# A change to a kernel

A Trainium2 kernel in raw Bass. Each change is traced through the code before it is run; then its result is given, and at the end why.

## The inputs

The reference program's inputs, by name, type and shape:

~~~text
L0_attn_x: float32 [4, 1024, 256]
L0_attn_Wq: float32 [256, 256]
L0_attn_Wk: float32 [256, 256]
L0_attn_Wv: float32 [256, 256]
L0_attn_Wg: float32 [256, 16]
L0_attn_bg: float32 [16]
L0_attn_Wo: float32 [256, 256]
L0_attn_bo: float32 [256]
L0_ffn_gate_w: float32 [8, 256]
L0_ffn_w_gate: float32 [8, 256, 176]
L0_ffn_w_up: float32 [8, 256, 176]
L0_ffn_w_down: float32 [8, 176, 256]
L0_ffn_shgate_w: float32 [256]
L0_ffn_shw_gate: float32 [256, 352]
L0_ffn_shw_up: float32 [256, 352]
L0_ffn_shw_down: float32 [352, 256]
~~~

## The kernel

This version passes the check below. Parts that the changes do not touch are left out, as marked.

~~~python
import concourse.bass as bass
from concourse import mybir
from collections import namedtuple
from contextlib import ExitStack
import numpy as np
F32 = mybir.dt.float32
F32R = mybir.dt.float32r
U32 = mybir.dt.uint32
I32 = mybir.dt.int32
BF16 = mybir.dt.bfloat16
ALU = mybir.AluOpType
ACT = mybir.ActivationFunctionType
AX = mybir.AxisListType
B, L, D = 4, 1024, 256
# ... lines 15 to 20 left out
NT = B * L // P
NG = NT // GT
# ... lines 23 to 29 left out
SLOTS = 2 * NT + E - 1
# ... lines 31 to 50 left out
C_OWN = C_TOK + NT
# ... lines 52 to 54 left out
def constants():
# ... lines 56 to 72 left out
    c[:, C_TOK:C_TOK + NT] = 2 * (np.arange(NT)[None, :] * P + p[:, None]) + 0.5
# ... lines 74 to 96 left out
EARLY = (("l", 31), ("e", 32), ("l", 32), ("e", 33), ("l", 33))
AHEAD = 2
# ... lines 99 to 108 left out
class Plan:
    def __init__(self):
# ... lines 111 to 115 left out
        self.units, self.units_by, self.halved = 0, {}, []
        self.pending, self.unit_key, self.rs, self.xn_last = [], [], {}, {}
# ... lines 118 to 128 left out
    def add(self, name, *a):
        self.steps.append((name, a))
# ... lines 131 to 145 left out
        before = self.norms[r][4]
        assert before is None or before[0] != "gu" or before in self.at, before
        self.take(("xt", r, k), self.small(r, f"xt{k}"))
        self.add("xt", r, k)
        if self.norms[r][0] != "R":
            self.add("xt_low", r, k)
        elif k == KD - 1:
            self.add("turned_store", r)
    def rout(self, r):
        self.take(("rout", r), self.small(r, "rout"))
        self.add("rout", r)
    def logit(self, r):
        self.take(("logit", r), self.small(r, "logit"))
        self.add("logit", r)
    def rank(self, r):
        self.take(("rank", r), self.small(r, "rank"))
        self.add("rank", r)
    def scale(self, r, half):
        self.add("scale", r, half)
        self.scaled.append((r, half))
    def before(self, f, g):
        r = getr(self.rs, (f, g))
        slot = SLOT_OF[f][g]
        return [lambda: (r.append(self.norm("F", g, f, slot, ("gu", f, g, 1, 2))), self.add("stats", r[0])),
                lambda: self.scale(r[0], 0), lambda: self.scale(r[0], 1)]
    def later(self, g):
        r = getr(self.rs, (1, g))
        return ([lambda: (r.append(self.norm("R", g, 1, None, None)), self.add("stats", r[0])),
                 lambda: self.scale(r[0], 0), lambda: self.scale(r[0], 1)] + self.route(1, g))
    def again(self, g):
        return [lambda: self.back(g), lambda: self.add("turned_split", g)]
    def back(self, g):
        slot = SLOT_OF[1][g]
        self.backs[g] = slot, self.slot_last.get(slot), sum(x[0] == slot for x in self.backs.values())
        self.slot_last[slot] = ("gu", 1, g, 1, 2)
        self.add("turned_back", g)
    def route(self, f, g):
        r = getr(self.rs, (f, g))
        return ([lambda: self.xt(r[0], 0), lambda: self.xt(r[0], 1), lambda: self.rout(r[0]), lambda: self.logit(r[0]),
                 lambda: (self.add("top", r[0]), self.add("weights", r[0])), lambda: self.add("members", r[0]),
                 lambda: self.rank(r[0]), lambda: self.add("place", r[0])]
                + [lambda q=q: [self.add("scatter", r[0], *x, self.downs(f, x)) for x in q] for q in self.rows(f)])
    def rows(self, f):
        each = [(c, k) for c in range(GT) for k in range(2)]
        return [[x] for x in each] if f == 0 else [each[i:i + 2] for i in range(0, len(each), 2)]
    def downs(self, f, x):
        if self.phase == "attend":
            return 0
        return self.units - len(self.pending) + (1 if f == 0 else (2 * x[0] + x[1]) * 2 // 3)
    def shared(self, f, g):
        return [lambda hf=hf, j=j: self.unit(f, g, hf, j) for hf in range(2) for j in range(3)]
    def unit(self, f, g, hf, j):
        m = self.units
        self.units += 1
        if self.pending:
            self.hidden(self.pending[-1])
        self.take(("gu", f, g, hf, j), "GU")
        self.add("gate_up", f, g, SLOT_OF[f][g], hf, j, m)
        self.unit_key.append(("gu", f, g, hf, j))
        if len(self.pending) == LAG:
            self.down()
# ... lines 207 to 213 stand in the diff
        self.hidden(self.pending[0])
        f, g, hf, j, m = self.pending.pop(0)
        if j == 0:
            self.take(("py", f, g, hf), "PY")
        self.add("down", f, g, hf, j, m)
        if j == 2:
            self.add("shared_add", f, g, hf, m)
    def flush(self):
        while self.pending:
            self.down()
    def flow(self, f, done):
        steps = []
        for g in range(NG):
            todo = list(zip((-6, 3, 5, 9, 9.5, 14, 16.5, 17, 17.5, 21.5, 24.5, *(25 + 1.25 * i for i in range(2 * GT))), self.before(f, g) + self.route(f, g)))
            if g == 1:
                todo[0] = (-.3, todo[0][1])
            steps += [(10 * g + at, s) for at, s in todo[done.get(g, 0):]]
        return steps
    def weave(self, *lists):
        for _, s in sorted(sum(lists, []), key=lambda x: x[0]):
            s()
    def count(self, f):
        self.take(("count", f))
        self.add("count", f)
        self.add("slots", f, 0)
    def slots(self, f, part):
        self.add("slots", f, part)
    def table(self, f, between):
        self.count(f)
        between[0]()
        self.slots(f, 1)
        self.slots(f, 2)
        for s in between[1:]:
            s()
        self.flush()
    def experts(self, f):
        self.phase = "experts"
        self.units_by[f] = self.units
        self.add("expert_start", f)
        for j in range(XGD):
            self.add("fetch", f, j)
        self.xg(f, 0)
        self.xg(f, 1)
        for j in range(SLOTS + 3):
            if j < SLOTS:
                self.take(("g", f, j), "G")
                self.add("expert_up", f, j)
            if 0 <= j - 1 < SLOTS:
                self.take(("ht", f, j - 1))
                self.add("expert_turn", f, j - 1)
            if 0 <= j - 2 < SLOTS:
                self.take(("y", f, j - 2))
                self.add("expert_down", f, j - 2)
            if f == 1 and j == 4:
                self.end_back[0][0]()
            if f == 0 and j in WP_AT:
                self.add("split", NP - KD + WP_AT.index(j))
            if j + 2 < SLOTS:
                self.xg(f, j + 2)
            if j + XGD < SLOTS:
                self.add("fetch", f, j + XGD)
    def xg(self, f, j):
        self.take(("xg", f, j))
        self.add("expert_x", f, j)
    def stage(self):
        def prepare(k):
            self.add("split", k)
            if k + 2 < NP:
                self.add("load", k + 2)
                self.add("rows", k + 2)
        self.add("load", 0)
        self.add("load", 1)
        self.add("rows", 0)
        self.add("rows", 1)
        units = [s for g in range(6) for s in self.shared(0, g)]
        head = 31
        self.weave(self.flow(0, {}), [(2.9, lambda: prepare(0)), (8, lambda: prepare(1)), (8.5, lambda: self.add("gates"))],
                   [(14 + 4.9 * (k - 2), lambda k=k: prepare(k)) for k in range(2, NP - KD)],
                   [(12.5 + 2.9 * u, s) for u, s in enumerate(units[:head])])
        self.table(0, units[head:])
        self.experts(0)
        self.phase = "feed"
# ... lines 296 to 304 stand in the diff
        rest = units[head:]
        for k, s in zip((3, 7), self.end_back[1]):
            rest.insert(k, s)
        ready_now = [g for g in range(NG) if 6 * (g + 1) <= head]
        for groups in (SUMS_FIRST, ready_now, [g for g in range(NG) if g not in ready_now and g not in SUMS_FIRST]):
            for k in range(2):
                for g in groups:
                    self.add("sum", 1, g, k)
        for g in (*ready_now, SUMS_FIRST[0], *(g for g in range(NG) if g not in ready_now and g not in SUMS_FIRST), *SUMS_FIRST[1:]):
            for hf in range(2):
                self.add("store", g, hf)
        for s in rest:
            s()
        self.flush()
    def attention(self, fill):
        begin, early, late, end = {}, {}, {}, {}
        def put(where, tick, step):
            where.setdefault(tick, []).append(step)
        self.add("attend_start")
        for k in (1, 3, 4):
            self.slot_last[k] = ("wo", NT - 1)
        for i in range(NT):
            put(early, i - 11, lambda i=i: (i < GT and self.add("combine", i), self.add("tile_sum", i // GT, i % GT)))
            put(late, i - 11, lambda i=i: self.add("tile_mean", i // GT, i % GT))
            put(early, i - 10, lambda i=i: self.add("tile_variance", i // GT, i % GT))
        for g in range(NG):
            r = []
            first = 4 * g
            slot = A_SLOT[g % 2]
            put(late, first - 7, lambda g=g, r=r, slot=slot: (r.append(self.norm("A", g, 0, slot, ("v", 4 * g + 3))), self.add("stats", r[0])))
            put(end, first - 6, lambda r=r: (self.scale(r[0], 0), self.scale(r[0], 1)))
            for k in range(KD):
                put(late, first - 5 + k, lambda r=r, k=k: (self.take(("xt", r[0], k)), self.add("xt", r[0], k)))
                put(early, first - 4 + k, lambda r=r, k=k: self.add("xt_low", r[0], k))
            put(late, first - 3, lambda r=r, g=g: self.beta(r[0], g))
            put(late, first - 2, lambda g=g: self.decay(g))
            put(end, first - 3, lambda g=g: self.add("beta_tanh", g))
            put(early, first - 2, lambda g=g: self.add("beta_decay", g))
            put(begin if g < NG - 1 else late, first - 1 - g // (NG - 1), lambda g=g: self.add("decay_copy", g))
        for g in range(1, NG):
            put(late, 4 * g - 16, lambda g=g: self.add("sum", 0, g, 0))
            put(late, 4 * g - 14, lambda g=g: self.add("sum", 0, g, 1))
        for i in range(NT):
            if i < GT:
                put(late, i - 12, lambda i=i: self.add("collect", i))
            put(late, i - 2, lambda i=i: self.add("bias", i))
        for i in range(NT):
            put(late, i + 2, lambda i=i: self.add("row_mean", i // GT, i % GT))
            put(end, i + 2, lambda i=i: self.add("row_variance", i // GT, i % GT))
        for g in range(NG - 1):
            t, steps = 4 * g, self.later(g)
            where = ((early, 6), (end, 6), (early, 7), (early, 8), (early, 8), (early, 9), (late, 9), (early, 10), (late, 10), (early, 11), (late, 11),
                     (late, 11), (late, 12), (late, 13 if g < NG - 4 else 12), (late, 14 if g < NG - 4 else 13))
            if g == NG - 2:
                where = ((late, 5), (end, 5), (early, 6), (late, 6), (late, 6), (early, 7), (late, 7), (late, 7), (early, 8), (late, 8), (end, 8))
            for (w, k), s in zip(where, steps):
# ... lines 361 to 367 stand in the diff
        for (w, k), s in zip(((end, 29), (late, 31)), again[1]):
            put(w, k, s)
        self.end = [((0, 2.1, 2.2, 2.3), self.later(NG - 2)[11:]), ((-1, 2, 2.05, 6.7, 6.8, 9, 10, 10.1, 10.5, 13.5, 13.7, 14, 14.1, 14.2, 14.3), self.later(NG - 1))]
        self.end += [(at, again[g]) for g, at in ((2, (1, 5)), (3, (1.2, 12)), (4, (5, 24)), (7, (14,)), (5, (17.5, 30)))]
        self.end_back = again[6][:1], again[6][1:] + again[7][1:]
        fill = list(fill)
        for n in range(-12, NT + 2):
            if n == -3:
                self.flush()
            if n == -2:
                assert not fill
                self.phase = "attend"
            for _ in range(FILL.get(n, 0)):
                fill.pop(0)()
            self.chunk(n, begin.get(n, []), early.get(n, []), late.get(n, []), end.get(n, []))
    def beta(self, r, g):
        self.take(("beta", g))
        self.add("beta", r, g)
    def decay(self, g):
        self.take(("decay", g))
        self.add("decay", g)
    def chunk(self, n, begin, early, late, end):
        here, new, turn = 0 <= n < NT, 0 <= n + AHEAD < NT, 0 <= n + 1 < NT
        if here:
            self.at["scores", n] = tuple(self.uses[:4])
            self.add("scores", n)
        if turn:
            self.add("phi", n + 1)
        for s in begin:
            s()
        if here:
            self.add("mask", n, 0)
        if new:
            self.take(("qk", n + AHEAD), "QK")
            self.take(("v", n + AHEAD), "V")
            self.add("proj", n + AHEAD)
        if here:
            self.add("mask", n, 1)
            self.take(("o", n), "O")
            self.add("carry", n, 0)
        if 0 <= n - 2 < NT:
            self.take(("wo_turn", n - 2), "W")
            self.add("wo_turn", n - 2)
        if turn:
            self.take(("turn", n + 1), "V")
            self.add("turn", n + 1)
        if here:
            self.add("carry", n, 1)
        for s in early:
            s()
        if here:
            self.add("values", n, 0)
            if n % CB != CB - 1:
                self.take(("ds", n), "D")
                self.add("state", n)
        if 0 <= n - 1 < NT:
            self.take(("back", n - 1), "B")
            self.add("back", n - 1)
            self.add("attend", n - 1)
        if 0 <= n - 2 < NT:
            self.take(("wo", n - 2), "R")
# ... lines 429 to 432 left out
        if new:
            self.add("phi_exp", n + AHEAD)
# ... lines 435 to 438 left out
        if new:
            self.add("scale_v", n + AHEAD)
        for s in end:
            s()
def mix(first, second, between):
    n, m = len(first), len(second)
    done = 0
    for k, s in enumerate(first):
# ... lines 447 to 452 left out
def run(plan, parts):
    for name, a in plan.steps:
        if name in parts:
            parts[name](*a)
def build(nc, x_d, wq_d, wk_d, wv_d, wg_d, bg_d, wo_d, bo_d, gw_d, eg_d, eu_d, ed_d, sgw_d, sg_d, su_d, sd_d, c_d, pad_d, xs_d, y_d, xt_d, out_d):
    plan = Plan()
    at, units, norms = plan.at, plan.unit_key, [Norm(*n) for n in plan.norms]
    ctx = ExitStack()
    with ctx:
# ... lines 462 to 465 left out
        X = sb("X", [P, NT, D])
# ... lines 467 to 494 left out
        RSR = sb("RSR", [P, NT])
        NBR = sb("NBR", [P, NT])
# ... lines 497 to 501 left out
        SGC = sb("SGC", [P, NT])
        POSU = sb("POSU", [P, 2, NT], U32)
# ... lines 504 to 620 left out
        s_th, s_dn, s_sd = sem("gate_silu"), sem("down_done"), sem("down_loaded")
# ... lines 622 to 643 left out
            if u.n > 0:
                eng.wait_ge(s_free[u.bank], u.n)
            return PS[u.bank]
        def ready(eng, key):
            u = at[key]
            eng.wait_ge(s_full[u.bank], u.full + 1)
            return PS[u.bank]
        def taken(eng, key):
            u = at[key]
            eng.wait_ge(s_free[u.bank], u.n + 1)
        def full(key):
            return s_full[at[key].bank]
        def free(key):
            return s_free[at[key].bank]
        def shaped(ap, like):
            s = like.shape
            if len(s) == 2:
                return ap
            if len(s) == 3:
                return ap.rearrange("p (a b) -> p a b", a=s[1])
            return ap.rearrange("p (a b c) -> p a b c", a=s[1], b=s[2])
        pieces = []
        for w, m in enumerate((sg_d, su_d)):
            pieces.append(([(P, 0, 2 * HS, 2, m.rearrange("(k p) h -> p k h", p=P))], [(P, 0, 2 * HS, SGU, w)]))
        for e in range(E):
            ld = [(P, 0, 4 * HE, -1 - w, m[e].rearrange("(k p) h -> p k h", p=P)) for w, m in enumerate((eg_d, eu_d))]
            pieces.append((ld, [(P, 0, 4 * HE, EGU, 3 + e)]))
        for e in range(E):
            ld = [(P, 0, D, 0, ed_d[e, 0:P, :]), (REST, D, 2 * D, 0, ed_d[e, P:HE, :])]
            pieces.append((ld, [(P, 0, D, ED, 20 + e), (REST, D, 2 * D, ER, 40 + e)]))
        for k in range(KD):
            ld = [(P, w * D, w * D + m.shape[1], 0, m[k * P:(k + 1) * P, :]) for w, m in enumerate((wq_d, wk_d, wv_d))]
            pieces.append((ld, [(P, 0, QKV, WP, 60 + k)]))
        assert len(pieces) == NP
        def targets(W, which):
            if which < 2:
                return [w[:, which].rearrange("p k n -> p (k n)") for w in W]
            if which < 20:
                return [w[:, which - 3].rearrange("p k n -> p (k n)") for w in W]
            if which < 40:
                return [w[:, which - 20] for w in W]
            if which < 60:
                return [W[a:a + REST, which - 40] for a in (0, DUP)]
            return [w[:, which - 60, :] for w in W]
        splits = [len(c) for _, c in pieces]
        staged = [0, 0]
        arrive = []
        for k, (ld, _) in enumerate(pieces):
            staged[k % 2] += 16 * len(ld)
            arrive.append(staged[k % 2])
        def high_by(k):
            return sum(splits[:k])
        def low_by(k):
            return sum(splits[k % 2:k + 1:2])
        def stored(r, k):
            return 16 * GT * sum(n.kind in "FR" and n.xn == k for n in norms[:r])
        def f_end(f):
            return 1 + max(i for i, n in enumerate(norms) if n.kind in "FR" and n.f == f)
        norm_f = {n.g: i for i, n in enumerate(norms) if n.kind == "F"}
        norm_a = {n.g: i for i, n in enumerate(norms) if n.kind == "A"}
        def routed(r):
# ... lines 705 to 711 stand in the diff
            return [a[0] for name, a in plan.steps if name == "turned_split"].index(g)
        def states(n):
            return n - n // CB
        def sums(f, g):
            return 16 * (f + (g > 0))
        def y_stores(f, k):
            per = len(range(k, SLOTS, YSD))
            return 16 * per * (f + 1)
        @block.sync
        def _(sp):
            for c in range(GT):
                sp.dma_start(X[:, c:c + 1, :], xt_view[:, c:c + 1, :]).then_inc(s_first[c], 16)
            sp.dma_start(CN[:, 0:C_FIRST], c_d[:, 0:C_FIRST]).then_inc(s_const, 16)
            def load(k):
                if k >= 2:
                    sp.wait_ge(s_wlo[k % 2], low_by(k - 2))
                stage = STG[k % 2]
                for rows, a, b, t, src in pieces[k][0]:
                    dst = stage[0:rows, a:b]
                    if t > 0:
                        dst = dst.rearrange("p (t n) -> p t n", t=t)
                    if t < 0:
                        dst = dst.rearrange("p (k w n) -> p k w n", k=KD, w=2)[:, :, -1 - t, :]
                    sp.dma_start(dst, src).then_inc(s_stage[k % 2], 16)
            def rows(k):
                g = k + 1
                if g < NG:
                    sp.dma_start(X[:, g * GT:(g + 1) * GT, :], xt_view[:, g * GT:(g + 1) * GT, :]).then_inc(s_x[g], 16)
                if k == 0:
                    sp.dma_start(SD[:, 0:2, :], sd_d[0:2 * P, :].rearrange("(t p) d -> p t d", p=P)).then_inc(s_sd, 16)
                    sp.dma_start(SD[0:HJ[2], 2, :], sd_d[2 * P:HS, :]).then_inc(s_sd, 16)
                if k == 2:
                    sp.dma_start(xs_d[E * ROWS:E * ROWS + P, :].rearrange("(a b) d -> a (b d)", a=16), pad_d[E].rearrange("(a b) d -> a (b d)", a=16)).then_inc(s_padw, 16)
                if k == 1:
                    sp.dma_start(CN[:, C_FIRST:C_ALL], c_d[:, C_FIRST:C_ALL]).then_inc(s_tables, 16)
                if k == NP - 1:
                    sp.dma_start(BO[:, :], bo_d.rearrange("(a n) -> a n", a=1).broadcast_to([P, D])).then_inc(s_bo, 16)
                    sp.dma_start(WO[:, :, :], wo_d.rearrange("(k p) n -> p k n", p=P)).then_inc(s_wo, 16)
            def slots(f, part):
                if part > 0:
                    return
                sp.wait_ge(s_padr, f + 1)
                _, ends = nc.values_load_multi_w_load_instructions(PADI[0:1, 0:E], engines=[mybir.EngineType.SP], min_val=0, max_val=E * ROWS - P,
                                                                   skip_runtime_bounds_check_because="rows that were counted")
                for e, row in enumerate(ends):
                    sp.dma_start(xs_d[bass.ds(row, P), :].rearrange("(a b) d -> a (b d)", a=16), pad_d[e].rearrange("(a b) d -> a (b d)", a=16)).then_inc(s_padw, 16)
            def fetch(f, j):
                if j == 0:
                    for k in range(len(XN)):
                        for h in range(2):
                            if stored(f_end(f), k) > 0:
                                sp.wait_ge(s_sct[k][h], stored(f_end(f), k))
                    sp.wait_ge(s_padw, 16 * (E * (f + 1) + 1))
                    sp.wait_ge(s_eid, f + 1)
                if j >= XGD:
                    ready(sp, ("xg", f, j - XGD))
                    sp.wait_ge(s_dest, f * SLOTS + j - XGD + 1)
                row = sp.value_load(ROWI[0:1, j:j + 1], min_val=0, max_val=E * ROWS)
                sp.dma_start(XG[j % XGD], xs_d[bass.ds(row, P), :]).then_inc(s_fetch[j % XGD], 16)
            def collect(i):
                if i == 0:
# ... lines 773 to 782 left out
            def turned_back(g):
                slot, last, _ = plan.backs[g]
# ... lines 785 to 798 left out
            run(plan, {"load": load, "rows": rows, "slots": slots, "fetch": fetch, "collect": collect, "turned_store": turned_store, "turned_back": turned_back, "store": store})
            sp.wait_ge(s_store, 32 * NG)
        @block.gpsimd
        def _(pool):
# ... lines 803 to 851 left out
            def scatter(r, c, k, downs):
                n = norms[r]
                i = n.g * GT + c
                if downs > 0:
                    pool.wait_ge(s_dn, downs)
                pool.indirect_dma_start(out=xs_d, out_offset=bass.IndirectOffsetOnAxis(ap=POSU[:, k, i:i + 1], axis=0),
                                        in_=XN[n.xn][:, c, :], in_offset=None).then_inc(s_sct[n.xn][c // 2], 16)
            def expert_start(f):
# ... lines 860 to 863 left out
                pool.wait_ge(s_dn, plan.units_by[f])
# ... lines 865 to 909 left out
            run(plan, {"gates": gates, "stats": stats, "bias": bias, "place": place, "scatter": scatter, "expert_start": expert_start, "expert_down": expert_down, "sum": sum_, "attend_start": attend_start,
                       "proj": proj, "scale_v": scale_v, "state": state})
        @block.scalar
        def _(act):
# ... lines 914 to 957 left out
            def turned_split(g):
                slot, _, q = plan.backs[g]
# ... lines 960 to 1007 left out
            def gate_up(f, g, slot, hf, j, m):
                h = HJ[j]
                t = ready(act, ("gu", f, g, hf, j))
                if m >= 2:
                    taken(act, units[m - 2])
                a(TH[f][m % 2][0:h, :], t[0:h, 0:HALF], ACT.Silu).then_inc(s_th, 1)
            def down_split():
                ready(act, ("v", NT - 1))
                a(SDS[0][:, 0:2, :], SD[:, 0:2, :], ACT.Copy)
                a(SDS[0][0:HJ[2], 2, :], SD[0:HJ[2], 2, :], ACT.Copy).then_inc(s_sdh, 1)
            def hidden(j, m):
                taken(act, units[m])
                if m - 3 >= first_unit:
                    act.wait_ge(s_dn, m - 2)
                a(HUS[0][m % 3][0:HJ[j], :], HU[1][m % 3][0:HJ[j], :], ACT.Copy).then_inc(s_huh, 1)
            def expert_x(f, j):
                t = ready(act, ("xg", f, j))
                if j == 0:
                    act.wait_ge(s_dn, plan.units_by[f])
# ... lines 1027 to 1096 left out
            run(plan, {"split": split, "down_split": down_split, "hidden": hidden, "turned_split": turned_split, "scale": scale, "xt": xt, "rout": rout, "logit": logit, "weights": weights, "tile_sum": tile_sum, "tile_mean": tile_mean, "tile_variance": tile_variance, "row_mean": row_mean, "row_variance": row_variance, "gate_up": gate_up, "state": state, "expert_x": expert_x, "expert_up": expert_up,
# ... lines 1098 to 1100 left out
        def _(dve):
# ... lines 1102 to 1109 left out
            def split(k):
                stage = STG[k % 2]
                for i, (rows, a, b, W, which) in enumerate(pieces[k][1]):
                    hi, lo = targets(W, which)
                    dve.wait_ge(s_whi, high_by(k) + i + 1)
                    v.tensor_tensor(lo, stage[0:rows, a:b], hi.bitcast(F32), ALU.subtract).then_inc(s_wlo[k % 2], 1)
            def stats(r):
                n = norms[r]
                if n.kind != "F":
                    return
                settle()
                if n.g > 0:
                    dve.wait_ge(s_x[n.g], 16)
                for c in range(GT):
                    if r == 0:
                        dve.wait_ge(s_first[c], 16)
                    v.bn_stats(ST[:, c, :], X[:, n.g * GT + c, :])
                settle()
                for c in range(GT):
                    v.bn_aggr(MV[:, c, :], ST[:, c, :])
                settle()
                if r >= 2:
                    dve.wait_ge(s_rstd, r - 1)
                v.tensor_scalar(NM[:, n.g % 2, :], MV[:, :, 0], -1.0, None, ALU.mult)
                v.tensor_scalar(VE[:, n.g % 2, :], MV[:, :, 1], LN_EPS, None, ALU.add).then_inc(s_var, 1)
            def xt_low(r, k):
                n = norms[r]
                dve.wait_ge(s_xh, highs(r) * KD + k + 1)
                t = PS[at["xt", r, k].bank]
                v.tensor_tensor(XT[n.slot][1][:, k, :], t[:, :], XT[n.slot][0][:, k, :].bitcast(F32), ALU.subtract).then_inc(free(("xt", r, k)), 1)
            def turned_split(g):
                slot = plan.backs[g][0]
                dve.wait_ge(s_bh, split_by(g) + 1)
                v.tensor_tensor(XT[slot][1].rearrange("p k n -> p (k n)"), XTP[slot], XT[slot][0].bitcast(F32).rearrange("p k n -> p (k n)"),
                                ALU.subtract).then_inc(s_bl, 1)
            def top(r):
                n = norms[r]
                taken(dve, ("logit", r))
                if r == 0:
                    dve.wait_ge(s_const, 16)
                for c in range(GT):
                    v.max(TOP[:, c, :], LG[:, c, 0:E])
                settle()
                v.tensor_tensor(GAP[:, :], TOP[:, :, 1], TOP[:, :, 0], ALU.subtract).then_inc(s_gap, 1)
                for c in range(GT):
                    v.max_index(IDX[:, c, :], TOP[:, c, :], LG[:, c, 0:E])
            def members(r):
                n = norms[r]
                v.tensor_copy(MEMB[:, :, 0], CN[:, C_BASE:C_BASE + E] if n.g == 0 else RUN[:, :, GT])
                settle()
                v.tensor_copy(TOPI[:, :, :].rearrange("p k c -> p c k"), IDX[:, :, 0:2])
                v.tensor_copy(XN[n.xn][:, :, D + 1], IDX[:, :, 0])
                settle()
                v.tensor_tensor(HOT, bc(bc(iota[:, 0:E], 1, GT), 1, 2), bc(TOPI[:, :, :], 3, E), ALU.is_equal)
                settle()
                v.tensor_tensor(MEMB[:, :, 1:GT + 1].rearrange("p e t -> p t e"), HOT[:, 0], HOT[:, 1], ALU.add)
                settle()
                v.tensor_tensor_scan(RUN.rearrange("p e t -> p (e t)"), CN[:, C_RESET:C_BASE], MEMB.rearrange("p e t -> p (e t)"), 0.0,
                                     ALU.mult, ALU.add).then_inc(s_hot, 1)
            def gate_up(f, g, slot, hf, j, m):
                h = HJ[j]
                t = PS[at["gu", f, g, hf, j].bank]
                dve.wait_ge(s_th, m + 1)
                if m >= 3:
                    dve.wait_ge(s_dn, m - 2)
# ... lines 1175 to 1180 stand in the diff
                dve.wait_ge(s_huh, m - first_unit + 1)
                v.tensor_tensor(HUS[1][m % 3][0:HJ[j], :], HU[1][m % 3][0:HJ[j], :], HUS[0][m % 3][0:HJ[j], :].bitcast(F32), ALU.subtract).then_inc(s_hul, 1)
            def shared_add(f, g, hf, m):
                i = g * GT + 2 * hf
                dve.wait_ge(s_dn, m + 1)
                t = PS[at["py", f, g, hf].bank]
                if f == 1 and g in SUMS_FIRST and hf == 0:
                    dve.wait_ge(s_sum[1][g], sums(1, g))
                if hf == 0:
                    dve.wait_ge(s_sgc, f * NG + g + 1)
                settle()
                for c in range(2):
                    last = v.scalar_tensor_tensor(X[:, i + c, :], t[:, c * D:(c + 1) * D], SGC[:, i + c:i + c + 1], X[:, i + c, :], ALU.mult, ALU.add)
                last.then_inc(free(("py", f, g, hf)), 1)
            def place(r):
                n = norms[r]
                tiles = slice(n.g * GT, (n.g + 1) * GT)
                t = ready(dve, ("rank", r))[:, 0:GT * E].rearrange("p (e t) -> p t e", e=E)
                v.tensor_tensor(TMP, HOT, bc(t, 1, 2), ALU.mult).then_inc(free(("rank", r)), 1)
                settle()
                v.tensor_reduce(POS[:, :, :], TMP, AX.X, ALU.add)
                settle()
                v.tensor_copy(POSU[:, :, tiles], POS[:, :, :]).then_inc(s_pos, 1)
            def slots(f, part):
                if part == 1:
                    spread()
                elif part == 2:
                    lines()
                if part > 0:
                    return
                t = ready(dve, ("count", f))
                v.tensor_scalar(PADI[:, :], t[0:1, 0:E], 1.0, None, ALU.add)
                v.tensor_tensor(CNT, t[:, 0:E], CN[:, C_ROW:C_ROW + E], ALU.subtract).then_inc(free(("count", f)), 1)
                settle()
                v.tensor_scalar(TILES, CNT, 63.5, 1.0 / P, ALU.add, ALU.mult)
                settle()
                v.tensor_scalar(TILES, TILES, ROUND, -ROUND, ALU.add, ALU.add).then_inc(s_padr, 1)
                settle()
                v.tensor_tensor_scan(CUM, TILES, TILES, 0.0, ALU.add, ALU.max)
                settle()
                v.tensor_tensor(SHIFT, CUM, TILES, ALU.subtract)
                v.tensor_scalar(UNUSED, iota[:, 0:SLOTS], CUM[:, E - 1:E], None, ALU.is_ge)
                settle()
                v.scalar_tensor_tensor(OFFS[:, :], iota[:, 0:SLOTS], 2.0 * P, UNUSED, ALU.mult, ALU.mult)
                v.scalar_tensor_tensor(SHIFT, iota[:, 0:E], float(ROWS // P), SHIFT, ALU.mult, ALU.subtract)
            def spread():
                settle()
                v.tensor_tensor(CMPE, bc(iota[:, 0:SLOTS], 2, E - 1), bc(CUM[:, 0:E - 1], 1, SLOTS), ALU.is_ge)
                v.tensor_tensor(DIFF, SHIFT[:, 1:E], SHIFT[:, 0:E - 1], ALU.subtract)
                settle()
                v.tensor_reduce(EIDB[:, :], CMPE, AX.X, ALU.add)
                settle()
                v.tensor_copy(EID[:, :], EIDB[0:1, :])
            def lines():
                settle()
                v.tensor_tensor(CMPE[0:1], CMPE[0:1], bc(DIFF[0:1], 1, SLOTS), ALU.mult)
                settle()
                v.tensor_reduce(LINE, CMPE[0:1], AX.X, ALU.add)
                settle()
                v.scalar_tensor_tensor(LINE, LINE, SHIFT[0:1, 0:1], iota[0:1, 0:SLOTS], ALU.add, ALU.add)
                settle()
                v.scalar_tensor_tensor(LINE, UNUSED[0:1], float(E * ROWS), LINE, ALU.mult, ALU.add)
# ... lines 1243 to 1330 left out
            run(plan, {"split": split, "down_split": down_split, "hidden": hidden, "turned_split": turned_split, "stats": stats, "xt_low": xt_low, "top": top, "members": members, "gate_up": gate_up,
                       "shared_add": shared_add, "place": place, "slots": slots, "expert_x": expert_x, "expert_up": expert_up,
                       "expert_turn": expert_turn, "combine": combine,  "attend_start": attend_start, "beta_decay": beta_decay, "decay_copy": decay_copy, "proj": proj,
                       "phi": phi, "mask": mask, "attend": attend, "wo_add": wo_add})
        @block.tensor
        def _(pe):
            mm = nc.tensor.matmul
            PASSES = ((0, 0), (0, 1), (1, 0))
            def split_done(k):
                pe.wait_ge(s_wlo[k % 2], low_by(k))
            def xt(r, k):
                t = fresh(pe, ("xt", r, k))
                if k == 0:
                    pe.wait_ge(s_xn, r + 1)
                for c in range(GT):
                    last = nc.tensor.transpose(t[:, c * P:(c + 1) * P], XN[norms[r].xn][:, c, k * P:(k + 1) * P], ident)
                last.then_inc(full(("xt", r, k)), 1)
            def rout(r):
                n = norms[r]
                t = fresh(pe, ("rout", r))
                for k in range(KD):
                    if n.kind == "F":
                        pe.wait_ge(s_xh, highs(r) * KD + k + 1)
                    else:
                        taken(pe, ("xt", r, k))
                if r == 0:
                    pe.wait_ge(s_small, 64)
                xt = XTR if n.kind == "R" else XTF
                for k in range(KD):
                    for c in range(GT):
                        last = mm(t[CG * c:CG * (c + 1), 0:P], WR[:, k, :], xt[:, k, c * P:(c + 1) * P],
                                  start=k == 0, stop=k == KD - 1, skip_group_check=True)
                last.then_inc(full(("rout", r)), 1)
            def logit(r):
                t = fresh(pe, ("logit", r))
                taken(pe, ("rout", r))
                nc.tensor.transpose(t[:, 0:P], LT, ident).then_inc(full(("logit", r)), 1)
            def gate_up(f, g, slot, hf, j, m):
                h = HJ[j]
                key = ("gu", f, g, hf, j)
                t = fresh(pe, key)
                if m == 0:
                    split_done(0)
                if hf == 0 and j == 0:
                    if f == 1:
                        pe.wait_ge(s_bl, split_by(g) + 1)
                    else:
                        for k in range(KD):
                            taken(pe, ("xt", norm_f[g], k))
                for w in range(2):
                    if m == 0 and w == 1:
                        split_done(1)
                    i = 0
                    for k in range(KD):
                        for a, b in PASSES:
                            last = mm(t[0:h, w * HALF:(w + 1) * HALF], SGU[b][:, w, k, j * P:j * P + h],
                                      XT[slot][a][:, k, hf * HALF:(hf + 1) * HALF], start=i == 0, stop=i == 3 * KD - 1, skip_group_check=True)
                            i += 1
                last.then_inc(full(key), 1)
            def down(f, g, hf, j, m):
                h = HJ[j]
                t = PS[at["py", f, g, hf].bank]
                if j == 0:
# ... lines 1394 to 1400 stand in the diff
                    for c in range(2):
                        for i, (a, b) in enumerate(PASSES):
                            last = mm(t[:, c * D:(c + 1) * D], HUS[a][m % 3][0:h, c * P:(c + 1) * P], SDS[b][0:h, j, :],
                                      start=j == 0 and c == 0 and i == 0, stop=j == 2 and i == len(PASSES) - 1, skip_group_check=True)
                    last.then_inc(s_dn, 1)
                    return
                taken(pe, units[m])
                for c in range(2):
                    last = mm(t[:, c * D:(c + 1) * D], HU[f][m % 3][0:h, c * P:(c + 1) * P], SD[0:h, j, :],
                              start=j == 0 and c == 0, stop=j == 2, skip_group_check=True)
                last.then_inc(s_dn, 1)
            def rank(r):
                t = fresh(pe, ("rank", r))
                n = norms[r]
                if r == 0:
                    pe.wait_ge(s_tables, 16)
                pe.wait_ge(s_hot, routed(r) + 1)
                mm(t[:, 0:GT * E], causal, MEMB[:, :, 1:GT + 1], start=True, stop=False, skip_group_check=True)
                mm(t[:, 0:GT * E], ones, RUN[:, :, 0:GT], start=False, stop=True, skip_group_check=True).then_inc(full(("rank", r)), 1)
            def count(f):
                t = fresh(pe, ("count", f))
                mm(t[:, 0:E], ones, RUN[:, :, GT], start=True, stop=True).then_inc(full(("count", f)), 1)
            def expert_x(f, j):
                t = fresh(pe, ("xg", f, j))
                pe.wait_ge(s_fetch[j % XGD], 16 * (f * len(range(j % XGD, SLOTS, XGD)) + j // XGD + 1))
                for k in range(KD):
                    last = nc.tensor.transpose(t[:, k * P:(k + 1) * P], XG[j % XGD][:, k * P:(k + 1) * P], ident)
                last.then_inc(full(("xg", f, j)), 1)
            ids = {}
            def expert_up(f, j):
                if j == 0:
                    pe.wait_ge(s_eid, f + 1)
                    if f == 0:
                        for k in range(NP - KD - 2, NP - KD):
                            split_done(k)
                e = ids[f, j] = pe.value_load(EID[0:1, j:j + 1], min_val=0, max_val=E - 1)
                t = fresh(pe, ("g", f, j))
                taken(pe, ("xg", f, j))
                i = 0
                for k in range(KD):
                    for a, b in PASSES:
                        last = mm(t[:, 0:2 * HE], XGR[j % 2][a][:, k, :], EGU[b][:, bass.ds(e, 1), k, :], start=i == 0, stop=i == 3 * KD - 1)
                        i += 1
                last.then_inc(full(("g", f, j)), 1)
            def expert_turn(f, j):
                t = fresh(pe, ("ht", f, j))
                taken(pe, ("g", f, j))
                for k in range(2):
                    last = nc.tensor.transpose(t[:, k * P:(k + 1) * P], H[j % 2][:, k * P:(k + 1) * P], ident)
                last.then_inc(full(("ht", f, j)), 1)
            def expert_down(f, j):
                e = ids[f, j]
                t = fresh(pe, ("y", f, j))
                taken(pe, ("ht", f, j))
                ht = HTR[j % 2]
                o = t[:, 0:D]
                for i, (a, b) in enumerate(PASSES):
                    mm(o, ht[a][:, 0, :], ED[b][:, bass.ds(e, 1), :], start=i == 0, stop=False)
                mm(o, ht[0][0:DUP + REST, 1, :], ER[0:DUP + REST, bass.ds(e, 1), :], start=False, stop=False)
                mm(o, ht[1][0:DUP + REST, 1, :], ER[0:DUP + REST, bass.ds(e, 1), :], start=False, stop=True).then_inc(full(("y", f, j)), 1)
            def beta(r, g):
# ... lines 1462 to 1556 left out
            def back(n):
                t = fresh(pe, ("back", n))
                if n + 1 < NT:
# ... lines 1560 to 1564 left out
            def wo_turn(n):
                t = fresh(pe, ("wo_turn", n))
                if n + 2 < NT:
# ... lines 1568 to 1582 left out
            run(plan, {"xt": xt, "rout": rout, "logit": logit, "gate_up": gate_up, "down": down, "rank": rank, "count": count, "expert_x": expert_x,
# ... lines 1584 to 1610 left out
~~~

## The check

Each version is built for the chip and then run in the instruction-level simulator with its race detector on. The run must end, and the outputs must be finite and agree with the reference within bounds. A version can fail by a data race, a semaphore race, a deadlock, NaN or inf, wrong values, a read of memory that it has not written, or a refusal by the build. The simulator fills memory that was never written with NaN and refuses most reads of bytes that still belong to an earlier tile.

## Change 1, to the kernel above

~~~diff
--- before.py
+++ after.py
@@ -207,7 +207,7 @@
         self.pending.append((f, g, hf, j, m))
     def hidden(self, unit):
         f, _, _, j, m = unit
-        if f == 1 and m not in self.halved:
+        if f == 1 and m not in self.halved and m >= self.units_by[0] + 12 + len(EARLY):
             self.halved.append(m)
             self.add("hidden", j, m)
     def down(self):
@@ -296,9 +296,9 @@
         self.attention(self.shared(0, 7) + self.shared(0, 6))
         self.phase = "feed"
         units = [s for g in range(NG) for s in self.shared(1, g)]
-        head = 21
+        head = 20
         todo = [list(zip(at, steps)) for at, steps in self.end]
-        self.weave(*todo, [(13.8, lambda: self.count(1)), (16, lambda: self.slots(1, 1)), (18.2, lambda: self.slots(1, 2))], [(.2 + 2.2 * u, s) for u, s in enumerate(units[len(EARLY):head])])
+        self.weave(*todo, [(13.8, lambda: self.count(1)), (16, lambda: self.slots(1, 1)), (18.2, lambda: self.slots(1, 2))], [(7, lambda: self.add("down_split"))], [(.2 + 2.2 * u, s) for u, s in enumerate(units[len(EARLY):head])])
         self.flush()
         self.experts(1)
         self.phase = "feed"
@@ -361,7 +361,6 @@
                 put(w, t + k, s)
         for (w, k), s in zip(EARLY, self.shared(1, 0)):
             put({"e": early, "l": late}[w], k, s)
-        put(end, NT - AHEAD, lambda: self.add("down_split"))
         again = [self.again(g) for g in range(NG)]
         for (w, k), s in zip(((late, 26), (late, 28)), again[0]):
             put(w, k, s)
@@ -705,7 +704,7 @@
             return sum(n.kind in "FR" for n in norms[:r])
         def figures(r):
             return r
-        first_unit = min(i for i, k in enumerate(plan.unit_key) if k[1] == 1)
+        first_unit = plan.halved[0]
         def highs(r):
             return sum(n.kind != "R" for n in norms[:r])
         def split_by(g):
@@ -1175,6 +1174,7 @@
                 v.tensor_tensor(HU[f][m % 3][0:h, :], t[0:h, HALF:2 * HALF], TH[f][m % 2][0:h, :], ALU.mult).then_inc(free(("gu", f, g, hf, j)), 1)
             def down_split():
                 dve.wait_ge(s_sdh, 1)
+                dve.wait_ge(s_dn, first_unit)
                 v.tensor_tensor(SDS[1][:, 0:2, :], SD[:, 0:2, :], SDS[0][:, 0:2, :].bitcast(F32), ALU.subtract)
                 v.tensor_tensor(SDS[1][0:HJ[2], 2, :], SD[0:HJ[2], 2, :], SDS[0][0:HJ[2], 2, :].bitcast(F32), ALU.subtract).then_inc(s_sdl, 1)
             def hidden(j, m):
@@ -1394,7 +1394,7 @@
                     fresh(pe, ("py", f, g, hf))
                 if m == 0:
                     pe.wait_ge(s_sd, 32)
-                if f == 1:
+                if m >= first_unit:
                     if m == first_unit:
                         pe.wait_ge(s_sdl, 1)
                     pe.wait_ge(s_hul, m - first_unit + 1)
~~~

### Trace

1. The diff, hunk by hunk.
- `Plan.hidden`: the split hidden path now also needs `m >= self.units_by[0] + 12 + len(EARLY)`.
- `stage`: `head` goes from 21 to 20, and the `down_split` step enters the closing weave at 7. The affected semaphores are s_sdh and s_sdl, the buffer SDS.
- `attention`: the old `down_split` at (end, NT - AHEAD) is removed.
- `first_unit = plan.halved[0]`: used by `hidden`, `down` and `down_split`.
- DVE `down_split`: new `dve.wait_ge(s_dn, first_unit)` before the SDS[1] writes.
- PE `down`: the SDS path is taken for `m >= first_unit` instead of `f == 1`.

2. Unit numbers. NT = 4*1024/128 = 32. The first stage makes shared(0,g) for g in 0..5, six units each, m = 0..35. `experts(0)` records units_by[0] = 36. Attention's fill is shared(0,7)+shared(0,6), 12 units, m = 36..47, and `assert not fill` confirms that all are issued. EARLY adds five at ticks 31 to 33, m = 48..52. The threshold is 36+12+5 = 53.

3. Is halved[0] exactly 53? units[5] is g=0, hf=1, j=2, issued as m=53 by the closing weave. `hidden` runs for it when the next unit is issued. So first_unit = 53.

4. Does the mixed PY group break accumulation? Units 51 and 52 (j=0,1) use HU[1] and SD; unit 53 (j=2) uses HUS and SDS. The only start is j==0, c==0 in unit 51, and unit 53 has start false for both halves. By the Trainium skill's PSUM page, the later matmuls add where bits are set, so the sum stays whole. This closes.

5. Are the hidden counters consistent? ACT's `hidden(j, 53)` has m-3 = 50, below 53, so there is no s_dn wait; s_huh becomes 1. DVE waits for 53-53+1 = 1, and PE waits for s_hul >= 1. For m=56 the ACT wait is s_dn >= 54. These numbers agree.

6. Times in the closing weave: `.2 + 2.2 * u` gives m=53 at 0.2, m=54 at 2.4, m=55 at 4.6, m=56 at 6.8 and m=57 at 9.0. The down_split step is at 7. `weave` sorts by time and `run` walks `plan.steps` in order on each engine. DVE therefore has gate_up(53), (54), (55), (56), and only then down_split.

7. Can DVE get through gate_up(56)? It executes `dve.wait_ge(s_dn, m - 2)`, which is s_dn >= 54. PE increments s_dn once per `down`, in unit order, so 54 needs downs 0..53 finished. Down(52) brings only 53.

8. Can PE finish down(53)? With first_unit = 53 it takes the new branch: `if m == first_unit: pe.wait_ge(s_sdl, 1)`. The printed increment of s_sdl is at the end of DVE's `down_split`, queued behind gate_up(56). The cycle is DVE gate_up(56) -> s_dn 54 -> PE down(53) -> s_sdl 1 -> DVE down_split -> DVE gate_up(56).

9. Does the omitted LAG value alter this? With LAG 2, down(53) is placed in unit 55's step, and PE stops there before gate_up(56), which DVE also needs through s_th. With LAG 3 it follows PE's gate_up(56), so DVE has its PSUM data but still waits for s_dn 54. With a greater LAG, down(53) comes later and still needs s_sdl. Each value leaves the cycle in place.

10. Was the old order free of it? There `down_split` was at tick 30, before EARLY's first unit at tick 31, so s_sdl did not depend on any of those units. The new `s_dn >= 53` wait alone would be met by down(52), which uses the plain path; the trouble is the position after gate_up(56).

11. Memory under SDS: the allocations are left out, so whether ACT's SDS[0] write at its new place meets another reader cannot be settled. The added `s_dn` wait guards only SDS[1] on DVE. `ready(act, ("v", NT - 1))` still stands before SDS[0]. A race there stays possible but is unshown.

12. Weighing: accumulation and counters close. The cycle in steps 7 and 8 depends on no timing, only on queue order and printed waits. The forecast is a hang in the closing weave, with DVE waiting for s_dn 54 or for the s_th behind it.

Verdict before the run: it deadlocks (chance of passing: 4 in 100).

### Result

The version deadlocked.

~~~text
DeadlockException: Deadlock detected!
simulate(): machine quiescent with 5 timeline(s) still parked — deadlock:
  Core 0: PE waits for DVE, DVE waits for PE.
  Core 0: PE is stuck at I-21156 (EventSemaphore, just before kernel.py:1403): down_low (Sem168) is 0 and must be >= 1. DVE I-11210 (TensorTensor, kernel.py:1179) would add 1, but comes 9 instructions after I-11197, where DVE is stuck.
  Core 0: DVE is stuck at I-11197 (Drain, just before kernel.py:1193): down_done (Sem165) is 53 and must be >= 54. PE I-21162 (Matmult, kernel.py:1403) would add 1, but comes 6 instructions after I-21156, where PE is stuck; 42 more instructions would add to it.
  Core 0: ACT is stuck at I-7376 (EventSemaphore, just before kernel.py:948): bank2_full (Sem102) is 89 and must be >= 90. PE I-21168 (Matmult, kernel.py:1346) would add 1, but comes 11 instructions after I-21156, where PE is stuck; 43 more instructions would add to it.
  Core 0: SP is stuck at I-1369 (EventSemaphore, just before kernel.py:781): bank2_free (Sem110) is 89 and must be >= 90. ACT I-7377 (Activation, kernel.py:948) would add 1, but comes 1 instruction after I-7376, where ACT is stuck; 43 more instructions would add to it.
  Core 0: PL is stuck at I-4021 (RegisterMove, just before kernel.py:856): down_done (Sem165) is 53 and must be >= 54. PE I-21162 (Matmult, kernel.py:1403) would add 1, but comes 6 instructions after I-21156, where PE is stuck; 42 more instructions would add to it.
~~~

## Trying a fix

Step 8 found the cycle. down_low is s_sdl, missing at PE's down(53); down_done is s_dn, held at 53. DVE's wait for 54 sits in shared_add(53), earlier than the step's gate_up(56). The split must follow unit 54, whose step issues down(52), and precede unit 55.

~~~diff
--- before.py
+++ after.py
@@ -299,5 +299,5 @@
         head = 20
         todo = [list(zip(at, steps)) for at, steps in self.end]
-        self.weave(*todo, [(13.8, lambda: self.count(1)), (16, lambda: self.slots(1, 1)), (18.2, lambda: self.slots(1, 2))], [(7, lambda: self.add("down_split"))], [(.2 + 2.2 * u, s) for u, s in enumerate(units[len(EARLY):head])])
+        self.weave(*todo, [(13.8, lambda: self.count(1)), (16, lambda: self.slots(1, 1)), (18.2, lambda: self.slots(1, 2))], [(4, lambda: self.add("down_split"))], [(.2 + 2.2 * u, s) for u, s in enumerate(units[len(EARLY):head])])
         self.flush()
         self.experts(1)
~~~

At 4 the split follows unit 54 (2.4) and precedes unit 55 (4.6). PE reaches down(52) without a later DVE step, so DVE's wait for s_dn 53 ends and s_sdl rises before shared_add(53). This rests on LAG 2, which the stuck positions support. The main risk is a hidden overlap of SDS with other buffers, since its allocation is left out; the old, earlier place makes that less likely. Chance of passing: 87 in 100.

The patched version deadlocked.

~~~text
DeadlockException: Deadlock detected!
simulate(): machine quiescent with 6 timeline(s) still parked — deadlock:
  Core 0: DVE waits for ACT, ACT waits for PE, PE waits for DVE.
  Core 0: DVE is stuck at I-11364 (EventSemaphore, just before kernel.py:1264): expert_silu (Sem199) is 71 and must be >= 72. ACT I-7480 (Activation, kernel.py:1033) would add 1, but ACT is stuck at it; 70 more instructions would add to it.
  Core 0: ACT is stuck at I-7480 (Activation, kernel.py:1033): bank7_full (Sem107) is 53 and must be >= 54. PE I-21496 (Matmult, kernel.py:1442) would add 1, but comes 10 instructions after I-21474, where PE is stuck; 23 more instructions would add to it.
[cut]
~~~

### A second try, on top of the first

The first fault is gone: the closing weave now ends, and a stop inside `experts(1)` shows. DVE waits for expert_silu 72, ACT for bank7_full 54, and PE stands 10 instructions before the matmul that gives it. PE's own line is cut. SLOTS is 71 if E is 8, so this is likely `expert_up(1, 0)`. The change's `head = 20` ends the weave on unit 19, which has j = 1; `flush` then runs its down, while j = 2, and so the `shared_add` that frees ("py", 1, 3, 0), comes after the experts. PE likely waits in `fresh` for that bank, which DVE frees only after `expert_up`. The head must be a multiple of three. 21 closes the group with the fewest moved units and keeps the spacing of the later `end_back` inserts.

~~~diff
--- before.py
+++ after.py
@@ -297,5 +297,5 @@
         self.phase = "feed"
         units = [s for g in range(NG) for s in self.shared(1, g)]
-        head = 20
+        head = 21
         todo = [list(zip(at, steps)) for at, steps in self.end]
         self.weave(*todo, [(13.8, lambda: self.count(1)), (16, lambda: self.slots(1, 1)), (18.2, lambda: self.slots(1, 2))], [(4, lambda: self.add("down_split"))], [(.2 + 2.2 * u, s) for u, s in enumerate(units[len(EARLY):head])])
~~~

Unit 20 has j = 2 and enters at 33.2, so the flush before `experts(1)` runs its down and `shared_add`, and no PY bank is held across the experts. The moved `down_split` and the threshold 53 stay. `ready_now` keeps three groups, and the passing kernel had this head. What remains is the mixed precision and the left-out overlaps of SDS, neither yet judged by a completed run; on balance a pass is likely. Chance of passing: 87 in 100.

The patched version passed the check.

The run confirms the two hunks together; the patched version was not run on a chip. The patch cures both stalls and gives up the change's `head = 20`; the later `down_split` and the threshold stay. No run tested `head = 21` alone. That PE waited in `fresh` for the bank held by ("py", 1, 3, 0) is inferred: PE's own message line is cut, and the lists of banks are left out. "The split must follow unit 54" is too strong: PE's `gate_up` of 54 needs no DVE step of that unit.

## Why change 1 failed

The deciding rule is in the code and the messages: each engine follows its own stream, and where each of two engines waits for an increment that stands behind the other's wait, neither wait ends. Before the change `down_split` stood at tick 30, ahead of the first EARLY unit at tick 31, so no `down` of the second stage could precede it. The run of the change and that of the first try together leave only a `LAG` of 2: with the first try, a `LAG` of 1 would put the `down` of unit 53 at 2.4, ahead of `down_split` even at 4.

The second fault has its own rule. A PSUM bank taken by the j = 0 `down` of a group is given back only by the group's `shared_add`, which `Plan.down` adds at j = 2; a group left open before another phase holds its bank through that phase. The old head ended on j = 2.

A chip would hang too, as the Trainium skill's page "Debugging Trainium Hangs" lists unsatisfiable semaphore waits as a cause.

The trace in hindsight. Steps 6 to 8 decided the first stall, and PE's half of the cycle is exact. Step 8's "DVE gate_up(56) -> s_dn 54" is false for the reported stall: DVE stops in `shared_add` of unit 53, whose wait the trace never examined; for `gate_up` of unit 56, m - 2 is also 54, so the value agreed. That stop rules out a `LAG` of 3 or more, since `gate_up` of unit 56 would then stall first. Step 9 rightly found that no value of `LAG` removes the deadlock. Step 10 puts the trouble in the wrong place with "the position after gate_up(56)": a place between `shared_add` of unit 53, at 4.6, and `gate_up` of unit 56 would hang as well.

The trace named the new `head` in step 1 and never followed it to the group that it leaves open, so it missed the second stall. Step 11's doubt over SDS[0] is settled for the simulator only: the patched version passes with no added guard on ACT.

To carry over. When a one-time preparation step is moved later in a static plan, compare its place with the first consumer's place, then list every wait on that consumer's completion that a preparing engine meets first, directly or through another engine, including follow-up steps such as `shared_add` that the plan adds implicitly. When a cut between phases moves, check that no group is left open across it while it holds a bank that the next phase takes.
